# A change to a kernel

A Trainium2 kernel in raw Bass. Each change is traced through the code before it is run; then its result is given, and at the end why.

## The inputs

From the reference program:

~~~python
kernel_name = 'mk_adaln_d1_jaxref_r8_5e3a0b'
~~~

The reference program's inputs, by name, type and shape:

~~~text
L0_attn_x: float32 [4, 1024, 128]
L0_attn_W_q: float32 [128, 128]
L0_attn_W_k: float32 [128, 128]
L0_attn_W_v: float32 [128, 128]
L0_attn_W_o: float32 [128, 128]
L0_ffn_sg: float32 [352, 128]
L0_ffn_su: float32 [352, 128]
L0_ffn_sd: float32 [128, 352]
L0_ffn_rg: float32 [7, 352, 128]
L0_ffn_ru: float32 [7, 352, 128]
L0_ffn_rd: float32 [7, 128, 352]
L0_ffn_wr: float32 [7, 128]
L0_ffn_rb: float32 [7]
L0_c: float32 [4, 128]
L0_wmod: float32 [128, 768]
~~~

## The kernel

This version passes the check below. Parts that the changes do not touch are left out, as marked.

~~~python
from contextlib import ExitStack
import numpy as np
import concourse.bass as bass
from concourse import mybir
F32 = mybir.dt.float32
BF16 = mybir.dt.bfloat16
I32 = mybir.dt.int32
F32R = mybir.dt.float32r
ALU = mybir.AluOpType
ACT = mybir.ActivationFunctionType
AX = mybir.AxisListType
B, S, D = 4, 1024, 128
# ... lines 13 to 16 left out
T = 128
TB = S // T
NT = B * TB
CH = 512
NP = 3
# ... lines 22 to 27 left out
NE, NI = 7, 352
EX = NE + 1
IC = [(0, 128), (128, 128), (256, 96)]
# ... lines 31 to 33 left out
CG = CH // T
DW = CH // 2
KW = S + DW
TOP = 2
GRP = 2
GB = B // GRP
GT = NT // GRP
GC = GB * S // CH
NC = GRP * GC
STG = (TOP * GB * S + NE * (T - 1)) // T
ST = GRP * STG
RW = D + 2 * NE
SB = 4
SU = 3 * SB
CST, _at = {}, 0
for _name, _w in (("before", T), ("ones", T), ("steps", GT), ("tiles", STG), ("token", NT), ("pad", RW), ("spare", ST)):
# ... lines 50 to 52 left out
def key_tile(c, k, at=None):
# ... lines 54 to 87 left out
def early_pieces(j, paired):
    inner, units, out = whole_pieces(j, paired), halves(paired), []
    for t, rows in enumerate(units):
        part = inner[len(inner) * t // len(units):len(inner) * (t + 1) // len(units)]
# ... lines 92 to 102 left out
    plan, at = [], 0
# ... lines 104 to 135 left out
RING_PIECES, RING_AT = [], {}
# ... lines 137 to 150 left out
def adaln_block(nc, x_d, wq_d, wk_d, wv_d, wo_d, sw_g_d, sw_u_d, sw_d_d, wr_d, rb_d, c_d, wmod_d,
# ... lines 152 to 154 left out
    slot_d = nc.dram_tensor("slot_rows_scratch", [ST * T, RW], F32, kind="Internal").ap()
    y_d = nc.dram_tensor("routed_results_scratch", [TOP * B * S + ST * T, D], F32, kind="Internal").ap()
    ctx = ExitStack()
    with ctx:
        def sb(name, shape, dt=F32, at=None):
            return (at or ctx).enter_context(nc.sbuf_tensor(name, shape, dt))
        def sem(name):
            return ctx.enter_context(nc.semaphore(name))
        xs = sb("xs", [T, NT, D])
        eye = sb("eye", [128, 128])
# ... lines 165 to 167 left out
        gate_b = sb("gate_b", [128, B, D])
# ... lines 169 to 172 left out
        y_in = [None, None]
# ... lines 174 to 178 left out
        y_in[1] = sb("y_second", [T, NT, D])
# ... lines 180 to 235 left out
        y_in[0] = sb("y_first", [T, NT, D], at=moe)
# ... lines 237 to 240 left out
        wd = sb("wd", [128, NE, len(IC), D], at=moe)
# ... lines 242 to 261 left out
        srow = sb("srow", [T, SB, RW], at=moe)
        s_weight = sb("s_weight", [T, ST], at=moe)
# ... lines 264 to 268 left out
        acc = sb("acc", [T, 2, CG, D], at=moe)
        h_hi = sb("h_hi", [D, 2, T], F32R, at=moe)
        h_lo = sb("h_lo", [D, 2, T], F32R, at=moe)
        hid_s = sb("hid_s", [T, 2, NI], at=moe)
        hidT = sb("hidT", [128, 2, len(IC), T], at=moe)
        y_s = sb("y_s", [T, SB, D], at=moe)
        ps = ctx.enter_context(nc.psum_tensor("ps", [128, 8, CH], F32))
# ... lines 276 to 299 left out
        s_seen_act, s_seen_pool, s_seen_dve = sem("s_seen_act"), sem("s_seen_pool"), sem("s_seen_dve")
# ... lines 301 to 375 left out
        s_scatter = [sem(f"s_scatter{g}") for g in range(GRP)]
        s_srow = [sem(f"s_srow{j}") for j in range(SB)]
        s_rowT = sem("s_rowT")
        s_meta = sem("s_meta")
# ... lines 380 to 383 left out
        s_shid = sem("s_shid")
        s_shidT = sem("s_shidT")
        s_hidT = sem("s_hidT")
        s_sdn = sem("s_sdn")
        s_y = sem("s_y")
        s_dest_i = sem("s_dest_i")
# ... lines 390 to 395 stand in the diff
        def quad(i, r):
            return 3 * i + r
        def third(i, r):
            return i + r // 3
        def ring_bank(x):
            return 5 + x % RING
# ... lines 402 to 410 left out
        def slot_steps(eng, first, last, body):
            for s in range(first, last + 1):
                body(0, s)
        def tile(i, r, lag):
            t = SU * i + (r - lag)
            if isinstance(t, int) and not 0 <= t < ST:
# ... lines 417 to 422 stand in the diff
        GTILES = [slice(g * GT, (g + 1) * GT) for g in range(GRP)]
        def turned(n):
            return hT[:, n % 2, :] if n % 4 < 2 else oT[:, n % 2, :]
        def needs(eng, semaphore, value):
            if not (isinstance(value, int) and value <= 0):
                eng.wait_ge(semaphore, value)
        @block.sync
        def _(sp):
            sp.dma_start(c_t[:], c_d).then_inc(s_c, 16)
            xv = x_d.rearrange("(t p) d -> p t d", p=T)
            for b in range(B):
                sp.dma_start(xs[:, b * TB:(b + 1) * TB, :], xv[:, b * TB:(b + 1) * TB, :]).then_inc(s_x[b], 16)
            for dst, src in ((wo[:], wo_d), (tri[:], tri_d), (wr[:], wr_d),
                             (rb[:], rb_d[0:1, :].to_broadcast((128, NE))), (cst[:], cst_d)):
                sp.dma_start(dst, src).then_inc(s_in, 16)
            for m in range(3):
                for g in range(2):
                    sp.dma_start(ka[m][g * HG + KR:(g + 1) * HG, :], ones_d.bitcast(BF16)).then_inc(s_ones, 16)
                    sp.dma_start(qa[m][g * HG + KR:g * HG + KS, :], ones_d[0:KS - KR, 0:HC * S // 2].bitcast(BF16)).then_inc(s_ones, 16)
            def spill(b):
                for p, cut in enumerate((s_hi, s_mid, s_parts)):
                    for w, scr in enumerate((qs_d, ks_d)):
                        sp.wait_ge(cut, (b * 2 + 1) * 2 + w + 1)
                        if w:
                            sp.wait_ge((s_kd_hi, s_kd_mid, s_kd_low)[p], b + 1)
                        at = NP - 1 - p if w else p
                        dst = scr[b * NG:(b + 1) * NG, at, :, :].rearrange("g r s -> r g s")
                        sp.dma_start(dst, qk_parts[:, b % 2, w, p, 0:KW if w else S]).then_inc(s_spill[b % 2], 16)
            def load_quad(i, r):
# ... lines 452 to 454 left out
                for g in range(2):
                    at = g * HG
                    for first, stop in RUNS:
# ... lines 458 to 461 left out
                        sp.dma_start(dst_q, q[g, q0:q0 + rows_in, :, :]).then_inc(s_qk_in[m], 16)
                        sp.dma_start(dst_k, k[g, k0:k0 + rows_in, :, :]).then_inc(s_qk_in[m], 16)
                        at += rows_in
            def load_shift(i, r):
                m = r % 3
                sp.wait_ge(s_mparts, quad(i, r) + 1)
                for g in range(2):
                    for p in range(NP):
                        row = g * HG + KS + p
                        sp.dma_start(qa[m][row:row + 1, :].rearrange("o (a t) -> o a t", t=T),
                                     mparts[m][g * HC * TB:(g + 1) * HC * TB, p, :]).then_inc(s_m_in[m], 16)
            UNIT = 16 * 2 * NP
            for b in range(B):
                spill(b)
                if b < 2:
                    sp.wait_ge(s_spill[b % 2], UNIT)
                    load_quad(0, b)
            for m in range(2):
                sp.wait_ge(s_spill[m], B // 2 * UNIT)
            load_shift(0, 0)
            sp.dma_start(w_raw[:, 0, :], sw_g_d[0, :, :]).then_inc(s_ws_in, 16)
            sp.dma_start(w_raw[:, 1, :], sw_u_d[0, :, :]).then_inc(s_ws_in, 16)
            for c, (i0, w) in enumerate(IC):
                sp.dma_start(wds[0:w, c, :], sw_d_d[0, i0:i0 + w, :]).then_inc(s_wds, 16)
            def body(i, r):
                n = quad(i, r)
                if not (isinstance(i, int) and n + 2 >= NQ):
                    if not (isinstance(i, int) and n == 0):
                        sp.wait_ge(s_scores, n * (2 * NS))
                    load_quad(i, r + 2)
                if not (isinstance(i, int) and n + 1 >= NQ):
                    load_shift(i, r + 1)
                if isinstance(i, int) and n == NQ - 2:
                    pad0, _ = CST["pad"]
                    sp.wait_ge(s_in, 16 * 5)
                    sp.dma_start(slot_d.rearrange("(t p) c -> p t c", p=T),
                                 cst[:, pad0:pad0 + RW].unsqueeze(1).to_broadcast((T, ST, RW))).then_inc(s_pad_out, 16)
            quads(sp, body)
            sp.wait_ge(s_ring_free, len(BY_DVE))
            for e in range(NE):
                sp.dma_start(w_whole[:, e, 0, :], sw_g_d[1 + e, :, :]).then_inc(s_wraw[e], 16)
                sp.dma_start(w_whole[:, e, 1, :], sw_u_d[1 + e, :, :]).then_inc(s_wraw[e], 16)
# ... lines 504 to 545 stand in the diff
            for m in range(3):
                nc.gpsimd.memset(v4[m][:], 0.0).then_inc(s_vzero, 1)
            pool.wait_ge(s_vzero, 3)
            for m in range(3):
                nc.gpsimd.memset(v4[m][:, :, :, DK:DK + 1], 1.0).then_inc(s_vzero, 1)
            pool.wait_ge(s_vzero, 6)
            def values(i, r):
                m = r % 3
                nc.gpsimd.tensor_copy(v4[m][:, :, :, 0:DK],
                                      v_all[:, bass.ds(quad(i, r), 1), :, :].rearrange("p n k (h d) -> p (n k) h d", h=HQ)
                                      ).then_inc(s_v4, 1)
            for n in range(2 * B):
                b, cols = n // 2, slice(n % 2 * CH, (n % 2 + 1) * CH)
# ... lines 559 to 562 left out
                for w in range(2):
                    pool.wait_ge(s_mid, n * 2 + w + 1)
                    pool.sem_inc(s_seen_pool, 1)
                    nc.gpsimd.tensor_tensor(qk_parts[:, b % 2, w, 2, cols], rot[:, n % 2, w, 1, :], qk_parts[:, b % 2, w, 1, cols],
                                            ALU.subtract).then_inc(s_parts, 1)
                if n % 2 == 0:
                    pool.wait_ge(s_kd_hi, b + 1)
                    nc.gpsimd.tensor_tensor(kd[:, 1, :], kd[:, 0, :], qk_parts[:, b % 2, 1, 0, S:KW], ALU.subtract).then_inc(s_kd_rest, 1)
                else:
                    pool.wait_ge(s_kd_mid, b + 1)
                    nc.gpsimd.tensor_tensor(qk_parts[:, b % 2, 1, 2, S:KW], kd[:, 1, :], qk_parts[:, b % 2, 1, 1, S:KW],
# ... lines 574 to 576 left out
            def gates():
                pool.wait_ge(s_raw, 4)
                pool.wait_ge(s_in, 16 * 5)
                for k, g in enumerate((gate_a, gate_b)):
                    row = g[:].rearrange("p b d -> p (b d)")
                    sign, mag = gtmp[:, 0, :], gtmp[:, 1, :]
                    nc.gpsimd.tensor_scalar(sign, row, 0.0, 2.0, ALU.is_ge, ALU.mult).then_inc(s_gsign, 1)
                    pool.wait_ge(s_gsign, 2 * k + 1)
                    nc.gpsimd.tensor_scalar(sign, sign, -1.0, None, ALU.add).then_inc(s_gsign, 1)
                    pool.wait_ge(s_gsign, 2 * k + 2)
                    nc.gpsimd.tensor_tensor(mag, row, sign, ALU.mult).then_inc(s_gmag, 1)
# ... lines 588 to 590 left out
                    nc.gpsimd.tensor_tensor(row, sign, mag, ALU.mult).then_inc(s_gates, 1)
                    pool.wait_ge(s_gates, k + 1)
                nc.gpsimd.tensor_scalar(mod2_rows[:, 1, :, :], mod2_rows[:, 1, :, :], 1.0, None, ALU.add).then_inc(s_gates, 1)
                nc.gpsimd.tensor_tensor(wo_gated[:], wo[:].unsqueeze(1).to_broadcast((D, B, D)), gate_a[:], ALU.mult).then_inc(s_wo, 1)
                pool.wait_ge(s_gates, 3)
            def shared_weights(n):
# ... lines 597 to 599 left out
                else:
                    c, (i0, w) = n - 1, IC[n - 1]
                    pool.wait_ge(s_wds, 16 * len(IC))
                    nc.gpsimd.tensor_tensor(wds_gated[0:w, :, c, :], wds[0:w, c:c + 1, :].to_broadcast((w, B, D)),
                                            gate_b[0:w, :, :], ALU.mult).then_inc(s_wds_gated, 1)
            def shift_parts(n):
                part = [mparts[n % 3][:, p, :] for p in range(NP)]
                pool.wait_ge(s_shift_free, n + 1)
                nc.gpsimd.tensor_tensor(mrest[:], mneg[:], part[0], ALU.subtract).then_inc(s_mrest, 1)
                pool.wait_ge(s_mrest, n + 1)
                nc.gpsimd.tensor_copy(part[1], mrest[:]).then_inc(s_mid_part, 1)
                pool.wait_ge(s_mid_part, n + 1)
                nc.gpsimd.tensor_tensor(part[2], mrest[:], part[1], ALU.subtract).then_inc(s_mparts, 1)
                pool.wait_ge(s_mparts, n + 1)
            def body(i, r):
# ... lines 615 to 619 left out
                for s, tiles in enumerate(STEPS):
# ... lines 621 to 624 left out
                    for c, k, q0, at in tiles:
# ... lines 626 to 628 left out
                        pool.sem_inc(s_seen_pool, 1)
# ... lines 630 to 635 left out
            def scatter(k, t):
                nc.gpsimd.indirect_dma_start(slot_d, bass.IndirectOffsetOnAxis(ap=slot[:, k, t:t + 1], axis=0),
                                             rows[:, t, :], None).then_inc(s_scatter[t // GT], 16)
            def modulate_rows(n):
                b, ts = n * CG // TB, slice(n * CG, (n + 1) * CG)
                pool.wait_ge(s_tp2, n + 1)
                pool.sem_inc(s_seen_pool, 1)
                nc.gpsimd.tensor_tensor(rows[:, ts, 0:D], rows[:, ts, 0:D],
                                        mod2_rows[:, 1, b:b + 1, :].to_broadcast((T, CG, D)), ALU.mult).then_inc(s_scaled, 1)
                pool.wait_ge(s_scaled, n + 1)
                pool.sem_inc(s_seen_pool, 1)
                nc.gpsimd.tensor_tensor(rows[:, ts, 0:D], rows[:, ts, 0:D],
                                        mod2_rows[:, 0, b:b + 1, :].to_broadcast((T, CG, D)), ALU.add).then_inc(s_rows, 1)
            for n in range(GC):
                modulate_rows(n)
            pool.wait_ge(s_rows, GC)
            pool.wait_ge(s_pad_out, 16)
            for x in range(TOP * GT):
# ... lines 654 to 656 left out
                pool.wait_ge(s_hid, len(IC) + 1 + x // 2)
                scatter(k, t)
            pool.wait_ge(s_rows_second, NC - GC)
            def scatter_second(n):
                k, t = n // GT, GT + n % GT
                if n % GT == 0:
                    pool.wait_ge(s_slot, TOP + k + 1)
# ... lines 664 to 667 left out
            def slot_step(i, r):
                at = tile(i, r, 3)
                if at:
                    t, j, times = at
                    pool.wait_ge(s_meta, t + 1)
                    pool.wait_ge(s_y, t + 1)
                    pool.sem_inc(s_seen_pool, 1)
                    d = (r - 3) % SU
                    nc.gpsimd.indirect_dma_start(y_d, bass.IndirectOffsetOnAxis(ap=s_dest[:, d:d + 1], axis=0),
                                                 y_s[:, j, :], None).then_inc(s_y_out[j], 16)
            stop = (ST - SB - 1) // SU
            for s in range(-2, 2 * SU):
                slot_step(0, s)
                if ahead + s + 2 < TOP * GT:
                    scatter_second(ahead + s + 2)
            with pool.Fori(2, stop) as i:
                for r in range(SU):
# ... lines 685 to 693 stand in the diff
            act.dma_start(wmod[:], wmod_d.rearrange("k (j f) -> k j f", j=6)).then_inc(s_wmod, 16)
            act.dma_start(eye[:], eye_d).then_inc(s_eye, 16)
            act.dma_start(wq[:], wq_d.rearrange("j k m -> k j m")).then_inc(s_wqkv, 16)
            act.dma_start(wk[:], wk_d.rearrange("j k m -> k j m")).then_inc(s_wqkv, 16)
            act.dma_start(wv[:], wv_d).then_inc(s_wqkv, 16)
            act.dma_start(cos[:], cos_d).then_inc(s_rope, 16)
# ... lines 700 to 702 left out
            for g, ts in enumerate(FIRST_PART):
                act.wait_ge(s_var, g + 1)
                nc.scalar.activation(rstd[:, ts], rstd[:, ts], ACT.Sqrt).then_inc(s_std, 1)
            act.wait_ge(s_mod, 1)
            def normalise1(n):
                act.wait_ge(s_rstd, 1)
                for t in range(n * CG, (n + 1) * CG):
                    last = nc.scalar.activation(xn[:, t, :], xs[:, t, :], ACT.Identity, scale=rstd[:, t:t + 1],
                                                bias=nbias[:, t:t + 1])
                last.then_inc(s_xn, 1)
            def modulate(n):
                b, u = n // 2, n % 2
                act.wait_ge(s_tp, n + 1)
                act.sem_inc(s_seen_act, 1)
                nc.scalar.activation(hT[:, u, :], ps[:, u, :], ACT.Identity, scale=mod1[:, 0, b:b + 1],
                                     bias=mod1[:, 1, b:b + 1]).then_inc(s_hT, 1)
            def project(n):
                b, u, cols = n // 2, n % 2, slice(n % 2 * CH, (n % 2 + 1) * CH)
                for w in range(2):
                    act.wait_ge(s_sum, n * 2 + w + 1)
                    nc.scalar.activation(qk_parts[:, b % 2, w, 0, cols], rot[:, u, w, 0, :], ACT.Copy).then_inc(s_hi, 1)
                if u == 1:
                    act.wait_ge(s_kd_rest, b + 1)
                    nc.scalar.activation(qk_parts[:, b % 2, 1, 1, S:KW], kd[:, 1, :], ACT.Copy).then_inc(s_kd_mid, 1)
                for w in range(2):
                    act.wait_ge(s_rest, n * 2 + w + 1)
                    nc.scalar.activation(qk_parts[:, b % 2, w, 1, cols], rot[:, u, w, 1, :], ACT.Copy).then_inc(s_mid, 1)
                if u == 0:
                    act.wait_ge(s_kd, b + 1)
                    nc.scalar.activation(qk_parts[:, b % 2, 1, 0, S:KW], kd[:, 0, :], ACT.Copy).then_inc(s_kd_hi, 1)
                act.wait_ge(s_v, n + 1)
                act.sem_inc(s_seen_act, 1)
                nc.scalar.activation(
                    v_all[:, b * NG:(b + 1) * NG, u * CG:(u + 1) * CG, :].rearrange("p g j e -> p j g e"),
                    ps[:, 6 + u, :].rearrange("p (j g e) -> p j g e", j=CG, g=NG), ACT.Copy).then_inc(s_v_free, 1)
# ... lines 738 to 747 left out
            for bank, dst in enumerate((gate_a[:], gate_b[:], mod2_rows[:, 0, :, :], mod2_rows[:, 1, :, :])):
                nc.scalar.activation(dst, ps[:, bank, :].rearrange("p (b d) -> p b d", b=B), ACT.Copy).then_inc(s_raw, 1)
            def shift_out(n):
# ... lines 751 to 756 left out
                nc.scalar.activation(mparts[n % 3][:, 0, :], neg, ACT.Copy, scale=-1.0).then_inc(s_shift_free, 1)
# ... lines 758 to 760 left out
            def keep_above(x):
                _, _, n, h, rows = RING_PIECES[x]
# ... lines 763 to 771 left out
            def copy_out(i, r, c):
# ... lines 773 to 776 left out
                nc.scalar.activation(outT[:, c, :], ps[:, 4, :], ACT.Copy).then_inc(s_outT, 1)
            def body(i, r):
                n = quad(i, r)
                first = isinstance(i, int) and n == 0
                for s in range(NS):
                    if not (first and s < 4):
                        act.wait_ge(s_pv, n * NS + s - 3)
                    for h in range(2):
# ... lines 785 to 787 left out
                        nc.scalar.activation(probs[(n * NS + s) % 4][:, 2 * h:2 * h + 2, 0:UNTIL[s] - FROM[s]], ps[:, 2 * h:2 * h + 2, FROM[s]:UNTIL[s]],
                                             ACT.Exp, scale=SCALE).then_inc(s_exp, 1)
# ... lines 790 to 795 left out
                    if s == 7 and first:
                        act.wait_ge(s_ws_in, 32)
                        nc.scalar.activation(ws_hi[:], w_raw[:], ACT.Copy).then_inc(s_ws_hi, 1)
# ... lines 799 to 804 left out
            def deviation(g):
                ts = PART[g]
                act.wait_ge(s_var2, g + 1)
                nc.scalar.activation(rstd[:, ts], rstd[:, ts], ACT.Sqrt).then_inc(s_std2, 1)
# ... lines 809 to 814 left out
            def modulate2(n):
# ... lines 816 to 819 left out
                act.sem_inc(s_seen_act, 1)
                nc.scalar.activation(turned(n), ps[:, TURN[u], :], ACT.Identity, scale=mod2[:, 0, b:b + 1],
                                     bias=mod2[:, 1, b:b + 1]).then_inc(s_hT2, 1)
                nc.scalar.activation(h2_hi[:, n * CH:(n + 1) * CH], ps[:, TURN[u], :], ACT.Identity,
                                     scale=mod2[:, 0, b:b + 1], bias=mod2[:, 1, b:b + 1]).then_inc(s_h2_hi, 1)
            def first_part(e):
                act.wait_ge(s_wraw[e], 32)
                nc.scalar.activation(w_hi[:, e, :, :], w_whole[:, e, :, :], ACT.Copy).then_inc(s_whi, 1)
# ... lines 828 to 830 left out
            def silu(n, pieces=range(len(IC))):
                for c in pieces:
                    i0, w = IC[c]
# ... lines 834 to 837 left out
            def turned_out(u):
                act.wait_ge(s_ot, u + 1)
                nc.scalar.activation(oT[:, u, :], ps[:, u, :], ACT.Copy).then_inc(s_oT, 1)
# ... lines 841 to 878 left out
            silu(4, (1,))
            first_part(5)
            silu(4, (2,))
            silu(5, (0, 1))
            exp7(1)
            silu(5, (2,))
# ... lines 885 to 890 stand in the diff
                    t, j, _ = at
                    t2 = j % 2
                    act.wait_ge(s_rowT, t + 1)
                    needs(act, s_sgu, t - 1)
                    nc.scalar.activation(h_hi[:, t2, :], ps[:, 0, 0:T], ACT.Copy).then_inc(s_h_hi, 1)
                at = tile(i, r, 0)
                if at:
                    t, j, _ = at
                    t2 = j % 2
# ... lines 900 to 924 stand in the diff
            def link(ins):
                chain[0] += 1
                ins.then_inc(s_link, 1)
                dve.wait_ge(s_link, chain[0])
            V = nc.vector
            dve.sem_inc(s_prod, 2)
            dve.sem_inc(s_hT, 2)
            def tile_stats(t0, count):
                for j in range(count):
                    V.bn_stats(stats[:, bass.ds(t0 + j, 1), :].rearrange("p o s -> p (o s)"),
                               xs[:, bass.ds(t0 + j, 1), :].rearrange("p o s -> p (o s)"))
            def variance(ts, done):
                m0, q0, m1, q1 = stats[:, ts, 1], stats[:, ts, 2], stats[:, ts, 4], stats[:, ts, 5]
                link(V.drain())
                V.tensor_tensor(part_a[:, ts], m0, m1, ALU.subtract)
                V.tensor_tensor(part_b[:, ts], q0, q1, ALU.add)
                link(V.tensor_tensor(mean[:, ts], m0, m1, ALU.add))
                V.tensor_tensor(part_a[:, ts], part_a[:, ts], part_a[:, ts], ALU.mult)
                V.tensor_scalar(part_b[:, ts], part_b[:, ts], 1.0 / D, EPS, ALU.mult, ALU.add)
                link(V.tensor_scalar(mean[:, ts], mean[:, ts], 0.5, None, ALU.mult))
                V.scalar_tensor_tensor(rstd[:, ts], part_a[:, ts], 0.25, part_b[:, ts], ALU.mult, ALU.add).then_inc(done, 1)
            def scale1(g):
                ts = FIRST_PART[g]
                dve.wait_ge(s_std, g + 1)
                link(V.reciprocal(rstd[:, ts], rstd[:, ts]))
            def scale2(g):
                ts = PART[g]
                dve.wait_ge(s_std2, g + 1)
                link(V.reciprocal(rstd[:, ts], rstd[:, ts]))
                V.scalar_tensor_tensor(nbias[:, ts], mean[:, ts], -1.0, rstd[:, ts], ALU.mult, ALU.mult).then_inc(s_rstd2, 1)
            dve.wait_ge(s_csilu, 1)
            V.tensor_copy(c_b[:], c_s[:].unsqueeze(2).to_broadcast((D, B, 128))).then_inc(s_cb, 1)
# ... lines 957 to 964 left out
            dve.sem_inc(s_mod, 1)
# ... lines 966 to 975 left out
            V.scalar_tensor_tensor(nbias[:, TB:NT], mean[:, TB:NT], -1.0, rstd[:, TB:NT], ALU.mult, ALU.mult).then_inc(s_rstd, 1)
            dve.wait_ge(s_rope, 32)
            for n in range(2 * B):
# ... lines 979 to 983 left out
                def products(w):
# ... lines 985 to 988 left out
                    V.tensor_tensor(rb_[w], ps[:, 3 + 2 * w, :], sin[:, cols], ALU.mult).then_inc(s_prod, 1)
                def rotated(w):
                    dve.wait_ge(s_prod, n * 2 + w + 3)
                    V.tensor_tensor(ra[w], ra[w], rb_[w], ALU.add).then_inc(s_sum, 1)
# ... lines 993 to 1009 left out
            def full_max(m):
                V.tensor_tensor(rowmax[m][:, :, CG:TB], rowmax[m][:, :, CG:TB], leftmax[m][:], ALU.max).then_inc(s_rowmax, 1)
            dve.wait_ge(s_in, 16 * 5)
            def ring_item(x):
                _, kind, n, h, what = RING_PIECES[x]
# ... lines 1015 to 1018 left out
                if h is not None:
                    row = h % 2 * HC + h // 2
                    dve.sem_inc(s_seen_dve, 1)
# ... lines 1022 to 1062 left out
            def chunk(n):
                return slice(n * CG, (n + 1) * CG)
# ... lines 1065 to 1158 left out
            def experts(g, end):
# ... lines 1160 to 1162 left out
                V.tensor_scalar(expert[:, g * STG:(g + 1) * STG], expert_f[:], float(NE - 1), None, ALU.min).then_inc(s_expert, 1)
            def modulate_rows(n):
                b, ts = n * CG // TB, chunk(n)
                dve.wait_ge(s_tp2, n + 1)
                dve.sem_inc(s_seen_dve, 1)
                link(V.tensor_tensor(rows[:, ts, 0:D], rows[:, ts, 0:D],
                                     mod2_rows[:, 1, b:b + 1, :].to_broadcast((T, CG, D)), ALU.mult))
                V.tensor_tensor(rows[:, ts, 0:D], rows[:, ts, 0:D],
                                mod2_rows[:, 0, b:b + 1, :].to_broadcast((T, CG, D)), ALU.add).then_inc(s_rows_second, 1)
            def hidden(n, c):
# ... lines 1173 to 1176 left out
                V.tensor_tensor(hid[0:w, n % 2, c, :], sgs[0:w, c, :], ps[0:w, 2 * (g % 2) + 1, :], ALU.mult).then_inc(s_hid, 1)
            def shared_sum(n):
                dve.wait_ge(s_dn, n + 1)
                V.tensor_tensor(xs[:, chunk(n), :], xs[:, chunk(n), :], ps[:, 4, :].rearrange("p (j d) -> p j d", j=CG),
                                ALU.add).then_inc(s_shared, 1)
# ... lines 1182 to 1255 left out
            hidden(7, 1)
            second_part(4)
            hidden(7, 2)
            shared_sum(6)
            slots(1, incl)
            second_part(5)
# ... lines 1262 to 1278 stand in the diff
                    t, j, _ = at
# ... lines 1280 to 1285 stand in the diff
                    t2 = j % 2
                    dve.wait_ge(s_ssilu, t + 1)
                    needs(dve, s_shidT, t - 1)
                    V.tensor_tensor(hid_s[:, t2, :], sg[:, t2, :], ps[:, 2 + 2 * t2, 0:NI], ALU.mult).then_inc(s_shid, 1)
                at = tile(i, r, -2)
                if at:
                    t, j, times = at
                    dve.wait_ge(s_srow[j], 16 * times + 16)
                    e = dve.value_load(expert[0:1, bass.ds(t, 1)], min_val=0, max_val=NE - 1)
                    V.tensor_copy(s_weight[:, bass.ds(t, 1)], srow[:, j, bass.ds(D + e, 1)])
                    d = (r + 2) % SU
# ... lines 1297 to 1312 stand in the diff
            pe.wait_ge(s_wmod, 16)
            pe.wait_ge(s_csilu, 1)
            for k, j in enumerate((0, 1, 3, 4)):
                last = MM(ps[:, 7, k * B:(k + 1) * B], wmod[:, j, :], c_s[:], start=True, stop=True)
            last.then_inc(s_mod1ps, 1)
            pe.wait_ge(s_eye, 16)
            def turn(n):
# ... lines 1320 to 1322 left out
                for j in range(CG):
                    last = nc.tensor.transpose(ps[:, u, j * T:(j + 1) * T], xn[:, n * CG + j, :], eye[:])
# ... lines 1325 to 1328 left out
            for n in range(2 * B):
                u = n % 2
                pe.wait_ge(s_hT, n + 3)
                for w, mat in enumerate((wq, wk)):
                    pe.wait_ge(s_prod, n * 2 + w + 1)
                    for j in range(2):
                        last = MM(ps[:, 2 + 2 * w + j, :], mat[:, j, :], hT[:, u, :], start=True, stop=True)
# ... lines 1336 to 1340 left out
                for j in range(CG):
                    last = MM(ps[:, 6 + u, j * D:(j + 1) * D], hT[:, u, j * T:(j + 1) * T], wv[:], start=True, stop=True)
# ... lines 1343 to 1359 left out
            def ring_write(x):
                _, kind, n, h, what = RING_PIECES[x]
# ... lines 1362 to 1481 left out
            def gate_up(n, pieces=range(len(IC))):
                cols = slice(n * CH, (n + 1) * CH)
                for c in pieces:
                    i0, w = IC[c]
# ... lines 1486 to 1493 left out
            def down(n):
                pe.wait_ge(s_hid, (n + 1) * len(IC))
# ... lines 1496 to 1515 left out
            pe.wait_ge(s_wds_gated, len(IC))
# ... lines 1517 to 1555 left out
            pe.wait_ge(s_wd, 16 * len(IC))
            pe.wait_ge(s_wlo, NE)
            pe.wait_ge(s_shared, NC)
            known = {}
            def expert_of(i, t, r):
                if r in known and r >= 0 and known[r][0] is i:
                    return known[r][1]
                known[r] = i, load_expert(t)
# ... lines 1564 to 1569 stand in the diff
                    t, j, times = at
                    t2 = j % 2
                    pe.wait_ge(s_srow[j], 16 * times + 16)
                    needs(pe, s_h_lo, t)
                    nc.tensor.transpose(ps[:, 0, 0:T], srow[:, j, 0:D], eye[:]).then_inc(s_rowT, 1)
                at = tile(i, r, 0)
                if at:
                    t, j, _ = at
                    t2 = j % 2
                    e = expert_of(i, t, r)
                    if isinstance(t, int) and t == ST - 1:
                        pe.wait_ge(s_h_lo, t + 1)
                    for k, (ht, wt) in enumerate(((h_hi, w_hi), (h_hi, w_lo), (h_lo, w_hi))):
                        for g in range(2):
# ... lines 1584 to 1608 stand in the diff
           L0_ffn_rg, L0_ffn_ru, L0_ffn_rd, L0_ffn_wr, L0_ffn_rb, L0_c, L0_wmod):
    import concourse.bacc as bacc
    from concourse.bass_utils import run_bass_kernel_spmd
    def rows(w, swap):
        w = np.asarray(w).reshape(NG, HQ, DK, D)
        if swap:
# ... lines 1615 to 1619 left out
    ang = np.arange(S, dtype=np.float32)[:, None] * freq[None, :].astype(np.float32)
# ... lines 1621 to 1625 left out
    cst = {"before": np.arange(T)[:, None] < np.arange(T)[None, :], "ones": np.ones((T, T)),
           "steps": np.tile(T * np.arange(GT), (T, 1)), "tiles": np.tile(np.arange(STG), (T, 1)),
           "token": np.arange(T)[:, None] + T * np.arange(NT)[None, :] + ST * T,
           "pad": np.zeros((T, RW)),
           "spare": np.arange(T)[:, None] + T * np.arange(ST)[None, :]}
# ... lines 1631 to 1633 left out
    vals = [
        np.asarray(L0_attn_x).reshape(B * S, D), both(L0_attn_W_q), both(L0_attn_W_k),
# ... lines 1636 to 1639 left out
        cos.astype(np.float32), sin.astype(np.float32), np.eye(128, dtype=np.float32), tri, cst,
# ... lines 1641 to 1652 left out
~~~

## The check

Each version is built for the chip and then run in the instruction-level simulator with its race detector on. The run must end, and the outputs must be finite and agree with the reference within bounds. A version can fail by a data race, a semaphore race, a deadlock, NaN or inf, wrong values, a read of memory that it has not written, or a refusal by the build. The simulator fills memory that was never written with NaN and refuses most reads of bytes that still belong to an earlier tile. The race detector takes semaphore waits and drains, with what follows from them, as order. Queue order serves between TensorE's matmuls and transposes, except in the row-tile case below; on another engine it does not order a compute instruction's write after an earlier compute instruction's read, whatever the distance. It also counts as data races, when nothing orders them, two engines on one PSUM bank and 32-partition quadrant, reads included; two matmuls from different row tiles of one tiling mode into one bank and quadrant; and two Pool instructions in which different Q7 cores both read or both write the same 16 partitions, the cores being counted from each operand's start partition. A wait on an engine's compute instruction covers its earlier compute instructions. Most reads of SBUF or PSUM bytes last written under another tensor's name are refused, padding included.

## Change 1, to the kernel above

~~~diff
--- before.py
+++ after.py
@@ -390,6 +390,7 @@
         s_y_out = [sem(f"s_y_out{j}") for j in range(SB)]
         s_y_in = [sem(f"s_y_in{n}") for n in range(NC)]
         s_y_sum = sem("s_y_sum")
+        s_sums = sem("s_sums")
         s_res = sem("s_res")
         s_out = sem("s_out")
         block = ctx.enter_context(nc.Block())
@@ -417,6 +418,8 @@
                 return None
             return t, (r - lag) % SB, SU // SB * i + (r - lag) // SB
         FIRST_PART = (slice(0, TB), slice(TB, NT))
+        READ = STG + SB + 5
+        COMBINE = READ + 3
         TURN = (5, 6)
         GROUPED = 7
         PART = (slice(0, (B - 1) * TB), slice((B - 1) * TB, NT))
@@ -504,42 +507,40 @@
             for c, (i0, w) in enumerate(IC):
                 sp.dma_start(wd[0:w, :, c, :], sw_d_d[1:EX, i0:i0 + w, :].rearrange("e p h -> p e h")).then_inc(s_wd, 16)
             sp.wait_ge(s_scatter[0], 16 * TOP * GT)
-            def load_rows(i, r):
-                at = tile(i, r, -SB - 1)
-                if at:
-                    t, j, times = at
-                    needs(sp, s_rowT, t - SB + 1)
-                    needs(sp, s_meta, t - SB + 1)
-                    sp.dma_start(srow[:, j, :], slot_d[bass.ds(t * T, T), :]).then_inc(s_srow[j], 16)
-            stop = (ST - SB - 1) // SU
-            second = (STG - SB - 1) // SU
-            for s in range(-SB - 1, SU):
-                load_rows(0, s)
-            with sp.Fori(1, second) as i:
-                for r in range(SU):
-                    load_rows(i, r)
-            sp.wait_ge(s_scatter[1], 16 * TOP * GT)
-            with sp.Fori(second, stop) as i:
-                for r in range(SU):
-                    load_rows(i, r)
             yv = y_d[ST * T:ST * T + TOP * B * S, :].rearrange("(k t p) d -> k p t d", k=TOP, p=T)
             ov = out_d.rearrange("(t p) d -> p t d", p=T)
-            def read_results(g):
+            def load_rows(t):
+                needs(sp, s_rowT, t - SB + 1)
+                needs(sp, s_meta, t - SB + 1)
+                sp.dma_start(srow[:, t % SB, :], slot_d[t * T:(t + 1) * T, :]).then_inc(s_srow[t % SB], 16)
+            def results_there(g):
                 for j in range(SB):
                     sp.wait_ge(s_y_out[j], 16 * ((STG * (g + 1) + SB - 1 - j) // SB))
-                for n in range(g * GC, (g + 1) * GC):
-                    for k in range(TOP):
-                        sp.dma_start(y_in[k][:, n * CG:(n + 1) * CG, :], yv[k, :, n * CG:(n + 1) * CG, :]).then_inc(s_y_in[n], 16)
-            def store(g):
-                for n in range(g * GC, (g + 1) * GC):
-                    sp.wait_ge(s_res, n + 1)
-                    sp.dma_start(ov[:, n * CG:(n + 1) * CG, :], xs[:, n * CG:(n + 1) * CG, :]).then_inc(s_out, 16)
-            read_results(0)
-            for s in range(stop * SU, ST - SB - 1):
-                load_rows(0, s)
-            store(0)
-            read_results(1)
-            store(1)
+            def read_result(n, k):
+                ts = slice(n * CG, (n + 1) * CG)
+                sp.dma_start(y_in[k][:, ts, :], yv[k, :, ts, :]).then_inc(s_y_in[n], 16)
+            def store(n):
+                sp.wait_ge(s_res, 2 * (n + 1))
+                sp.dma_start(ov[:, n * CG:(n + 1) * CG, :], xs[:, n * CG:(n + 1) * CG, :]).then_inc(s_out, 16)
+            for t in range(ST):
+                if t == STG:
+                    sp.wait_ge(s_scatter[1], 16 * TOP * GT)
+                load_rows(t)
+                if t == READ:
+                    results_there(0)
+                if 0 <= t - READ < TOP * GC:
+                    read_result(*divmod(t - READ, TOP))
+                for n in range(GC):
+                    if t == COMBINE + 6 * (n + 1) + SB:
+                        store(n)
+            for n in range(GC):
+                if COMBINE + 6 * (n + 1) + SB >= ST:
+                    store(n)
+            results_there(1)
+            for n in range(GC, NC):
+                read_result(n, 0)
+            for n in range(GC, NC):
+                store(n)
             sp.wait_ge(s_out, 16 * NC)
         @block.gpsimd
         def _(pool):
@@ -685,9 +686,9 @@
                     slot_step(i, r)
             for s in range(stop * SU, ST + 3):
                 slot_step(0, s)
-            for n in range(GC, NC):
-                ts = slice(n * CG, (n + 1) * CG)
-                pool.wait_ge(s_y_in[n], 16 * TOP)
+            for n in range(2 * GC, 2 * NC):
+                ts = slice(n * CG // 2, (n + 1) * CG // 2)
+                pool.wait_ge(s_y_in[n // 2], 16 * TOP)
                 nc.gpsimd.tensor_tensor(y_in[0][:, ts, :], y_in[0][:, ts, :], y_in[1][:, ts, :], ALU.add).then_inc(s_y_sum, 1)
         @block.scalar
         def _(act):
@@ -885,6 +886,26 @@
             first_part(6)
             silu(6)
             silu(7)
+            def result_out(i, r):
+                at = tile(i, r, 2)
+                if at:
+                    t, j, times = at
+                    t2 = j % 2
+                    act.wait_ge(s_sdn, t + 1)
+                    act.wait_ge(s_meta, t + 1)
+                    needs(act, s_y_out[j], 16 * times)
+                    act.sem_inc(s_seen_act, 1)
+                    nc.scalar.activation(y_s[:, j, :], ps[:, 6, 0:D], ACT.Copy, scale=s_weight[:, bass.ds(t, 1)]).then_inc(s_y, 1)
+            def products_out(i, r):
+                at = tile(i, r, 1)
+                if at:
+                    t, j, _ = at
+                    t2 = j % 2
+                    act.wait_ge(s_shidT, t + 1)
+                    needs(act, s_sdn, t - 1)
+                    nc.scalar.activation(hidT[:, t2, 0:2, :], ps[:, 5, 0:2 * T].rearrange("p (c t) -> p c t", c=2), ACT.Copy)
+                    w = IC[2][1]
+                    nc.scalar.activation(hidT[0:w, t2, 2, :], ps[0:w, 5, 2 * T:3 * T], ACT.Copy).then_inc(s_hidT, 1)
             def slot_step(i, r):
                 at = tile(i, r, -1)
                 if at:
@@ -900,25 +921,19 @@
                     act.wait_ge(s_sgu, t + 1)
                     needs(act, s_shid, t - 1)
                     nc.scalar.activation(sg[:, t2, :], ps[:, 1 + 2 * t2, 0:NI], ACT.Silu).then_inc(s_ssilu, 1)
-                at = tile(i, r, 2)
-                if at:
-                    t, j, times = at
-                    t2 = j % 2
-                    act.wait_ge(s_sdn, t + 1)
-                    act.wait_ge(s_meta, t + 1)
-                    needs(act, s_y_out[j], 16 * times)
-                    act.sem_inc(s_seen_act, 1)
-                    nc.scalar.activation(y_s[:, j, :], ps[:, 6, 0:D], ACT.Copy, scale=s_weight[:, bass.ds(t, 1)]).then_inc(s_y, 1)
-                at = tile(i, r, 1)
-                if at:
-                    t, j, _ = at
-                    t2 = j % 2
-                    act.wait_ge(s_shidT, t + 1)
-                    needs(act, s_sdn, t - 1)
-                    nc.scalar.activation(hidT[:, t2, 0:2, :], ps[:, 5, 0:2 * T].rearrange("p (c t) -> p c t", c=2), ACT.Copy)
-                    w = IC[2][1]
-                    nc.scalar.activation(hidT[0:w, t2, 2, :], ps[0:w, 5, 2 * T:3 * T], ACT.Copy).then_inc(s_hidT, 1)
+                if r < ST:
+                    result_out(i, r)
+                    products_out(i, r)
+                else:
+                    products_out(i, r)
+                    result_out(i, r)
             slot_steps(act, -1, ST + 1, slot_step)
+            for j in range(SB):
+                act.wait_ge(s_y_out[j], 16 * ((ST + SB - 1 - j) // SB))
+            yv = y_d[ST * T:ST * T + TOP * B * S, :].rearrange("(k t p) d -> k p t d", k=TOP, p=T)
+            for n in range(GC, NC):
+                ts = slice(n * CG, (n + 1) * CG)
+                act.dma_start(y_in[1][:, ts, :], yv[1, :, ts, :]).then_inc(s_y_in[n], 16)
         @block.vector
         def _(dve):
             chain = [0]
@@ -1262,17 +1277,20 @@
             experts(1, end)
             second_part(6)
             shared_sum(7)
-            def combine(n, part):
-                ts = chunk(n)
+            def combine(x):
+                n, part, half = x // 6, x % 6 // 2, x % 2
+                ts = slice(n * CG + half * CG // 2, n * CG + (half + 1) * CG // 2)
+                sums = acc[:, n % 2, half * (CG // 2):(half + 1) * (CG // 2), :]
                 if part == 0:
                     dve.wait_ge(s_y_in[n], 16 * TOP)
-                    link(V.tensor_tensor(acc[:, n % 2, :, :], y_in[0][:, ts, :], y_in[1][:, ts, :], ALU.add))
+                    V.tensor_tensor(sums, y_in[0][:, ts, :], y_in[1][:, ts, :], ALU.add).then_inc(s_sums, 1)
                 elif part == 1:
-                    link(V.tensor_tensor(acc[:, n % 2, :, :], acc[:, n % 2, :, :],
-                                         gate_b[:, n * CG // TB:n * CG // TB + 1, :].to_broadcast((T, CG, D)), ALU.mult))
+                    dve.wait_ge(s_sums, 4 * n + half + 1)
+                    V.tensor_tensor(sums, sums, gate_b[:, n * CG // TB:n * CG // TB + 1, :].to_broadcast((T, CG // 2, D)),
+                                    ALU.mult).then_inc(s_sums, 1)
                 else:
-                    V.tensor_tensor(xs[:, ts, :], xs[:, ts, :], acc[:, n % 2, :, :], ALU.add).then_inc(s_res, 1)
-            first_combine = ST - 3 * GC + 1
+                    dve.wait_ge(s_sums, 4 * n + half + 3)
+                    V.tensor_tensor(xs[:, ts, :], xs[:, ts, :], sums, ALU.add).then_inc(s_res, 1)
             def slot_step(i, r):
                 at = tile(i, r, -1)
                 if at:
@@ -1280,6 +1298,8 @@
                     t2 = j % 2
                     dve.wait_ge(s_h_hi, t + 1)
                     V.tensor_tensor(h_lo[:, t2, :], ps[:, 0, 0:T], h_hi[:, t2, :].bitcast(F32), ALU.subtract).then_inc(s_h_lo, 1)
+                if 0 <= r - COMBINE < 6 * GC:
+                    combine(r - COMBINE)
                 at = tile(i, r, 0)
                 if at:
                     t, j, _ = at
@@ -1297,16 +1317,14 @@
                     needs(dve, s_y_out[j], 16 * (times - SU // SB + 1))
                     V.tensor_tensor(s_dest[:, d:d + 1], srow[:, j, bass.ds(D + NE + e, 1)],
                                     cst[:, bass.ds(CST["spare"][0] + t, 1)], ALU.add).then_inc(s_meta, 1)
-                if isinstance(i, int) and first_combine <= r < first_combine + 3 * GC:
-                    combine(*divmod(r - first_combine, 3))
             dve.wait_ge(s_expert, GRP)
             slot_steps(dve, -2, ST + 1, slot_step)
-            for n in range(GC, NC):
-                b, ts = n // 2, chunk(n)
-                dve.wait_ge(s_y_sum, n - GC + 1)
-                link(V.tensor_tensor(acc[:, n % 2, :, :], y_in[0][:, ts, :], gate_b[:, b:b + 1, :].to_broadcast((T, CG, D)),
-                                     ALU.mult))
-                V.tensor_tensor(xs[:, ts, :], xs[:, ts, :], acc[:, n % 2, :, :], ALU.add).then_inc(s_res, 1)
+            for n in range(2 * GC, 2 * NC):
+                b, ts = n // 4, slice(n * CG // 2, (n + 1) * CG // 2)
+                part = acc[:, n // 2 % 2, n % 2 * (CG // 2):(n % 2 + 1) * (CG // 2), :]
+                dve.wait_ge(s_y_sum, n - 2 * GC + 1)
+                link(V.tensor_tensor(part, y_in[0][:, ts, :], gate_b[:, b:b + 1, :].to_broadcast((T, CG // 2, D)), ALU.mult))
+                V.tensor_tensor(xs[:, ts, :], xs[:, ts, :], part, ALU.add).then_inc(s_res, 1)
         @block.tensor
         def _(pe):
             MM = nc.tensor.matmul
@@ -1564,6 +1582,27 @@
                 return known[r][1]
             def load_expert(t):
                 return pe.value_load(expert[0:1, bass.ds(t, 1)], min_val=0, max_val=NE - 1)
+            def multiply_down(i, r):
+                at = tile(i, r, 2)
+                if at:
+                    t, j, _ = at
+                    t2 = j % 2
+                    e = expert_of(i, t, r - 2)
+                    pe.wait_ge(s_hidT, t + 1)
+                    needs(pe, s_y, t)
+                    for c, (i0, w) in enumerate(IC):
+                        last = MM(ps[:, 6, 0:D], hidT[0:w, t2, c, :], wd[0:w, bass.ds(e, 1), c, :],
+                                  start=(c == 0), stop=(c == len(IC) - 1))
+                    last.then_inc(s_sdn, 1)
+            def turn_products(i, r):
+                at = tile(i, r, 1)
+                if at:
+                    t, j, _ = at
+                    t2 = j % 2
+                    pe.wait_ge(s_shid, t + 1)
+                    for c, (i0, w) in enumerate(IC):
+                        last = nc.tensor.transpose(ps[0:w, 5, c * T:(c + 1) * T], hid_s[:, t2, i0:i0 + w], eye[:])
+                    last.then_inc(s_shidT, 1)
             def slot_step(i, r):
                 at = tile(i, r, -1)
                 if at:
@@ -1584,25 +1623,13 @@
                             last = MM(ps[:, 1 + 2 * t2 + g, 0:NI], ht[:, t2, :], wt[:, bass.ds(e, 1), g, :],
                                       start=(k == 0), stop=(k == 2))
                     last.then_inc(s_sgu, 1)
-                at = tile(i, r, 2)
-                if at:
-                    t, j, _ = at
-                    t2 = j % 2
-                    e = expert_of(i, t, r - 2)
-                    pe.wait_ge(s_hidT, t + 1)
-                    needs(pe, s_y, t)
-                    for c, (i0, w) in enumerate(IC):
-                        last = MM(ps[:, 6, 0:D], hidT[0:w, t2, c, :], wd[0:w, bass.ds(e, 1), c, :],
-                                  start=(c == 0), stop=(c == len(IC) - 1))
-                    last.then_inc(s_sdn, 1)
-                at = tile(i, r, 1)
-                if at:
-                    t, j, _ = at
-                    t2 = j % 2
-                    pe.wait_ge(s_shid, t + 1)
-                    for c, (i0, w) in enumerate(IC):
-                        last = nc.tensor.transpose(ps[0:w, 5, c * T:(c + 1) * T], hid_s[:, t2, i0:i0 + w], eye[:])
-                    last.then_inc(s_shidT, 1)
+                if r < ST:
+                    multiply_down(i, r)
+                    turn_products(i, r)
+                else:
+                    pe.wait_ge(s_hidT, min(r, ST) - 1)
+                    turn_products(i, r)
+                    multiply_down(i, r)
             slot_steps(pe, -1, ST + 1, slot_step)
 _INS = ["x", "wq", "wk", "wv", "wo", "gate", "up", "down", "wr", "rb", "c", "wmod", "cos", "sin", "eye", "tri", "cst", "ones"]
 def kernel(L0_attn_x, L0_attn_W_q, L0_attn_W_k, L0_attn_W_v, L0_attn_W_o, L0_ffn_sg, L0_ffn_su, L0_ffn_sd,
~~~

### Trace

1. Hunks, in order.
   - New semaphore `s_sums`.
   - Constants `READ` and `COMBINE`.
   - SP tail: the `Fori` loads become an unrolled loop over t. Results are read per (n, k), stores move into the loop, and SP reads only k=0 for the second group. Touches `srow`, `slot_d`, `y_d`, `y_in`, `xs`, `s_y_out`, `s_y_in`, `s_res`.
   - Pool tail: half-chunk sums with `s_y_sum`.
   - ACT: `result_out` and `products_out` are split out, their order swaps for r >= ST, and ACT issues the k=1 reads.
   - DVE: `combine(x)` in half chunks on `acc`, `s_sums`, `s_res`, moved inside the step; the tail is in halves.
   - PE: `multiply_down` and `turn_products` (banks 6 and 5) swap for r >= ST with one new wait.

2. Constants. GB=2, GT=16, GC=4, NC=8, STG=(4096+889)//128=38, ST=76, SB=4, SU=12. So READ=47 and COMBINE=50. Combines run at DVE steps 50 to 73, inside `slot_steps(dve, -2, ST + 1, ...)`, which ends at 77. `slot_steps` passes Python ints, so `if r < ST` and the range tests are decided at build time.

3. Loads. The old lag -5 gave t=r+5, slot t%4. `srow[:, t % SB, :]` keeps that, and `needs(sp, s_rowT, t - SB + 1)` with the same on `s_meta` asks 1 at t=4, 44 at t=47 and 72 at t=75. Those are the transpose and the DVE copies of tile t-4, the readers of that slot. The reuse is ordered.

4. Does the later `s_scatter[1]` wait expose a read? It used to stand before t=29 (loads through step 23 reach t=28). Now it stands at t=38. Tiles 0 to 37 are group 0's, since STG=38 and `expert` is written at `g * STG:(g + 1) * STG`; their rows follow `sp.wait_ge(s_scatter[0], 16 * TOP * GT)`. The computation of `slot` is left out, but the old code too read tiles 0 to 28 before the second scatters were waited for, and the 38-tile bound is the padded worst case. Disjoint rows, given that split. For progress: the visible Pool steps start the second scatters from s=-2 and SP needs no tile beyond 37 to have been loaded for them.

5. SP at t=47: `results_there(0)` waits `(38 + 3 - j)//4` = 10, 10, 9, 9 completions. Group 0 tiles by slot are 0,4..36 (10), 1,5..37 (10), 2..34 (9), 3..35 (9). Could a later tile's partial increments meet 16*9 on slot 2? Tile 38's scatter follows its `s_y`, and ACT writes that `y_s` only after `needs(act, s_y_out[j], 16 * times)` with times=9, so tile 34 has fully landed. No mixing.

6. Deadlock of that wait? Tile 37's down projection is PE step 39, which has already needed the transpose of tile 40 (lag -1); DVE by step 39 has needed tile 41; Pool scatters at step 40. Loads through 47 are issued before SP blocks. It is released.

7. Reads and combines. (0,0) is read at t=47, (0,1) at 48, (3,0) at 53, (3,1) at 54. Combine x=0 at DVE step 50 waits `s_y_in[0]` for 32. Load 48 needs `s_rowT` and `s_meta` at 45: tile 44, at PE step 43 and DVE step 42. Chunk 3 is combined from step 68; its reads sit behind load 54, needing tile 50. No cycle. Rows read belong to tokens of the first half; tiles still scattering write second-half or spare rows, as "token" and "spare" separate them by `ST * T`.

8. Stores in the loop: t = 54 + 6(n+1) = 60, 66, 72, and 78 for n=3, which goes after the loop. Store 0 waits `s_res` >= 2, made by x=4 and 5 at DVE steps 54 and 55. Step 55 reads `srow` of tile 57, and SP has loaded 60. Store 2 at t=72 waits for 6, made at steps 66 and 67, needing tile 69. Covered. Final store waits 16: 8 from combines and 8 from the tail.

9. `s_sums` count for n=0: x=0 gives 1, x=1 gives 2; x=2 waits 1, gives 3; x=3 waits 2, gives 4; x=4 waits 3, x=5 waits 4. For n=1 x=6 gives 5 and x=8 waits 4+0+1=5. For n=3 the last wait is 12+1+3=16. Each wait names its own half's producer.

10. Question: does x=12 overwrite `acc[:, 0, 0:2, :]` while x=4 still reads it? VectorE queue order does not serve there. x=8 waits for 5, made by x=6, which follows x=4, and a wait covers earlier instructions. x=9 waits for 6 (x=7), which covers x=5 before x=13. The tail's n=8 takes `acc` 0, last read by x=16 and covered by x=20's wait for x=18. n=9 takes the other half, last read by x=17, covered likewise. n=10 takes `acc` 1, last read by x=22; the `link` of n=8 waits for a later DVE instruction. n=12 comes after the link of n=9, which covers n=8's add. Ordered.

11. Indices: half chunk n has batch n//4 (8 tiles per batch, 2 per half), matching `b = n // 4`; slices are `2n:2n+2`. The gate broadcast is `CG // 2`. Shapes agree.

12. Second-group reads. SP waits `s_y_out` for (79-j)//4 = 19 each and reads k=0; ACT waits 19 each and reads k=1 on its own queue. Both orders reach `y_d` through full completion counts; the Trainium skill's DMA page says only the full count means landed. `s_y_in[n]` gets 16 from each queue, and Pool waits 32, the total, so neither DMA alone meets it. Pool then writes `y_in[0]` in place and DVE waits `s_y_sum` n-7, one per half: 1 to 8. `y_in` is SBUF, legal for HWDGE and Pool.

13. PE tail, r=76: the new wait is `s_hidT` >= 75, then `turn_products` of tile 75 rewrites bank 5. The last reader is ACT's `hidT` copy of tile 74, increment 75. Before, `multiply_down` of 74 supplied that wait; the added line replaces it. Then tile 74 multiplies into bank 6 after `s_y` >= 74. At r=77 the wait is again 75, the transpose is absent, and tile 75 waits 76.

14. ACT tail, r=76: `products_out` of 75 waits `s_shidT` >= 76 and `s_sdn` >= 74 (tile 73, PE step 75, the last reader of `hidT` slot 1). Then `result_out` of 74 waits `s_sdn` 75. PE's transpose of 75 needs `s_shid` 76 from DVE step 75, which needs ACT's Silu at step 75, issued before that step's results. PE and ACT follow the same order, so no circular wait. Meanwhile banks 5 and 6 differ; bank 6 is rewritten only after `s_y`, which ACT raises after reading it.

15. Memory before use: `y_in[0]` and `acc` lie in `moe`; whatever they overlap is left out, but tile 37's results, awaited by SP, come after the whole attention and routing part. All their bytes are written under their own names (DMA, then the sum) before being read. One more semaphore against the 256 on the core, of which some are reserved, cannot be totalled from the printed lines.

16. Weighing. No fault is met first. The riskiest access is the early transpose into bank 5 at r=76, closed by `pe.wait_ge(s_hidT, min(r, ST) - 1)`; next is the reuse of `acc` without `link`, closed by the waits on `s_sums` four counts apart. What remains open is the left-out slot arithmetic and allocation. The version is expected to pass.

Verdict before the run: it passes the check (chance of passing: 87 in 100).

### Result

The version passed the check. It also gave the right result on a Trainium2 chip.

## Why change 1 passed

A near version failed with a data race:

~~~text
PsumBankConflict: PSUM bank conflict (core 0): Activation READ(ps) and the earlier PE WRITE(ps) both use PSUM bank 5, partitions 0-31, and nothing orders them: the earlier instruction is PE instruction #4054 and engine Activation is only synchronized with PE instructions through #4051.
Prior Instruction I-18807 :  PE Matmult out=[dt.float32@ps_set+2816:[[4096, 96], [1, 128]]] in=[dt.float32@eye_set:[[128, 128], [1, 128]], dt.float32@hid_s_set+608:[[704, 128], [1, 96]]] start_tensor_calc=True stop_tensor_calc=True is_transpose=True tile_size=(128, 128) tile_position=(0, 0)  update:S[s_shidT]++1
[cut]
~~~

From that version to this one:

~~~diff
--- before.py
+++ after.py
@@ -1628,4 +1628,5 @@
                     turn_products(i, r)
                 else:
+                    pe.wait_ge(s_hidT, min(r, ST) - 1)
                     turn_products(i, r)
                     multiply_down(i, r)
~~~

The risky place is the PE tail from `r >= ST`, where `turn_products` now runs before `multiply_down`. At r=76 it transposes tile 75 into bank 5, while ACT's `products_out` may still be reading tile 74 there into `hidT`. In the old order `multiply_down` of tile 74 came first, and its `pe.wait_ge(s_hidT, t + 1)` demanded 75, the count ACT raises after that read. With the order swapped, `pe.wait_ge(s_hidT, min(r, ST) - 1)` demands the same 75.

The near version lacks exactly that line. PE's last `s_hidT` wait was then 74, from tile 73 at r=75. Its message names an ACT read and a PE transpose in bank 5 with nothing ordering them. The transpose reads `hid_s_set+608`, which is 352+256: half 1, third piece, so an odd tile. At swapped steps only tile 75 is transposed. The message does not name the tile of the ACT read; it is likely tile 74's.

The deciding rule is that two engines may not use one PSUM bank and quadrant unordered. The message applies it, and the PSUM page states it for the chip, as a collision error. The near version on a chip: not run.

The trace in hindsight. Step 13 decided it: it found the early rewrite of bank 5 and named the added wait as the replacement for the one inside `multiply_down`. The trace has no errors. Steps 4 and 15 rest partly on left-out lines, the computation of `slot` and what shares `moe`. The pass settles both doubts for the simulator's inputs, and the right result on the chip agrees for the run made there. The semaphore total left open in step 15 is settled too, since the build accepted it.

To carry over. When a change swaps two stages on TensorE, list the waits inside the stage that moves later and check whether the stage now ahead relied on them before rewriting its PSUM bank.
